# A change to a kernel

A Trainium2 kernel in Tile for eight cores. Each change is traced through the code before it is run; then its result is given, and at the end why.

## The inputs

From the reference program:

~~~python
kernel_name = 'mk_flamingo_gated_d1_seqx_r4_d9bd2f'
~~~

The reference program's inputs, by name, type and shape, before any split over the cores:

~~~text
x: bfloat16 [4, 1024, 256]
ctx_768: bfloat16 [4, 154, 192]
g_xattn: bfloat16 [1]
g_ffn: bfloat16 [1]
L0_xattn_Wq: bfloat16 [256, 1024]
L0_xattn_Wk: bfloat16 [192, 1024]
L0_xattn_Wv: bfloat16 [192, 1024]
L0_xattn_Wo: bfloat16 [1024, 256]
L0_xattn_bo: bfloat16 [256]
L0_ffn_up: bfloat16 [8, 512, 256]
L0_ffn_gate: bfloat16 [8, 512, 256]
L0_ffn_down: bfloat16 [8, 256, 512]
L0_ffn_router: bfloat16 [8, 256]
L0_ffn_w_up_s: bfloat16 [512, 256]
L0_ffn_w_gate_s: bfloat16 [512, 256]
L0_ffn_w_down_s: bfloat16 [256, 512]
~~~

## The kernel

This version passes the check below.

~~~python
import concourse.bass as bass
from concourse import mybir
from concourse.libnrt import PhysicalAddress, get_dma_mask_from_physical, logical_to_physical_core_id
from concourse.masks import make_identity
F32 = mybir.dt.float32
F16 = mybir.dt.float16
BF = mybir.dt.bfloat16
I32 = mybir.dt.int32
ACT = mybir.ActivationFunctionType
ALU = mybir.AluOpType
AX = mybir.AxisListType
EN = mybir.EngineType
PSUM = bass.MemoryType.PSUM
B4 = ("core_a", "core_b")
ALL = ("core_a", "core_b", "hbm")
NS = 1024
def input_shard_spec():
    return {
        "x": (B4, "hbm", None),
        "ctx_768": (B4, None, None),
        "L0_ffn_up": (ALL, None, None),
        "L0_ffn_gate": (ALL, None, None),
        "L0_ffn_down": (ALL, None, None),
        "L0_ffn_w_up_s": (ALL, None),
        "L0_ffn_w_gate_s": (ALL, None),
        "L0_ffn_w_down_s": (ALL, None),
    }
def send_mask(src, dst, node):
    return get_dma_mask_from_physical(logical_to_physical_core_id(src, node), logical_to_physical_core_id(dst, node))
def kernel(tc, ins, outs):
    with tc.manual_schedule(engines={EN.PE, EN.DVE, EN.Activation}):
        _body(tc, ins, outs)
def _body(tc, ins, outs):
    nc = tc.nc
    out = outs[0]
    mm = nc.tensor.matmul
    act = nc.scalar.activation
    V = nc.vector
    groups = [list(range(8))]
    sk = dict(skip_group_check=True)
    with (
        tc.tile_pool(name="cst", bufs=1) as cst,
        tc.tile_pool(name="wrk", bufs=2) as wrk,
        tc.tile_pool(name="acc", bufs=1, space=PSUM) as accp,
        tc.tile_pool(name="ps", bufs=6, space=PSUM) as psp,
    ):
        def PS(shape, dt=F32):
            return psp.tile(shape, dt, name="p1")
        att_cm = tc.tile_pool(name="att", bufs=1)
        att = att_cm.__enter__()
        xt = cst.tile([128, 4, 256], BF, name="xt")
        xsrc = ins["x"][0].rearrange("(p t) d -> p t d", t=4)
        nc.sync.dma_start(out=xt[:, 0:2, :], in_=xsrc[:, 0:2, :])
        nc.scalar.dma_start(out=xt[:, 2:4, :], in_=xsrc[:, 2:4, :])
        wk = att.tile([96, 2, 1024], BF, name="wk")
        nc.scalar.dma_start(out=wk[:], in_=ins["L0_xattn_Wk"].rearrange("(k p) n -> p k n", p=96))
        cm = att.tile([77, 2, 192], BF, name="cm")
        nc.sync.dma_start(out=cm[:], in_=ins["ctx_768"][0].rearrange("(p a) d -> p a d", a=2))
        wq = att.tile([128, 2, 1024], BF, name="wq")
        nc.sync.dma_start(out=wq[:], in_=ins["L0_xattn_Wq"].rearrange("(k p) n -> p k n", p=128))
        gld = att.tile([128, 4, 256], BF, name="gld")
        uld = att.tile([128, 4, 256], BF, name="uld")
        dld = cst.tile([128, 2, 512], BF, name="dld")
        sgu = att.tile([128, 256], BF, name="sgu")
        sdl = att.tile([128, 128], BF, name="sdl")
        wv = att.tile([96, 2, 1024], BF, name="wv")
        nc.sync.dma_start(out=wv[:], in_=ins["L0_xattn_Wv"].rearrange("(k p) n -> p k n", p=96))
        nc.sync.dma_start(out=gld[:], in_=ins["L0_ffn_gate"][0].rearrange("(m p) c -> p m c", p=128))
        nc.sync.dma_start(out=uld[:], in_=ins["L0_ffn_up"][0].rearrange("(m p) c -> p m c", p=128))
        nc.sync.dma_start(out=dld[:], in_=ins["L0_ffn_down"][0].rearrange("(m p) c -> p m c", p=128))
        wo = att.tile([128, 8, 256], BF, name="wo")
        nc.sync.dma_start(out=wo[:], in_=ins["L0_xattn_Wo"].rearrange("(k p) n -> p k n", p=128))
        rt = att.tile([128, 256], BF, name="rt")
        gx = cst.tile([128, 1], BF, name="gx")
        gf = cst.tile([128, 1], BF, name="gf")
        bo = att.tile([1, 256], BF, name="bo")
        nc.scalar.preload_act_table_set("natural_log_exp_and_others")
        eps = cst.tile([128, 1], F32, name="eps")
        V.memset(eps[:], 1e-5)
        warm = att.tile([128, 512], BF, name="warm")
        V.memset(warm[:], 0.0)
        idb = cst.tile([128, 128], BF, name="idb")
        make_identity(nc, idb[:])
        nc.gpsimd.memset(rt[:], 0.0)
        nc.gpsimd.dma_start(out=rt[0:8, :], in_=ins["L0_ffn_router"][:, :])
        nc.gpsimd.dma_start(out=gx[:], in_=ins["g_xattn"][:].unsqueeze(0).partition_broadcast(128))
        nc.gpsimd.dma_start(out=gf[:], in_=ins["g_ffn"][:].unsqueeze(0).partition_broadcast(128))
        nc.gpsimd.dma_start(out=bo[:], in_=ins["L0_xattn_bo"][:].unsqueeze(0))
        idh = cst.tile([128, 128], F16, name="idh")
        def heat(n):
            wps = PS([128, 512])
            for i in range(n):
                mm(wps[:], warm[:, 0:128], warm[:], start=True, stop=True)
        heat(7)
        def layernorm(src, dst, nm, nact, between):
            mv = cst.tile([128, 4, 2], F32, name=nm + "mv")
            sts = [wrk.tile([128, 6], F32, name="%sst%d" % (nm, t)) for t in range(3)]
            ln = cst.tile([128, 4], F32, name=nm + "ln")
            rs = cst.tile([128, 4], F32, name=nm + "rs")
            sq = wrk.tile([128, 256], F32, name="sq")
            sum3 = cst.tile([128, 1], F32, name=nm + "sum")
            nm3 = cst.tile([128, 1], F32, name=nm + "nm")
            nmr = cst.tile([128, 2], F32, name=nm + "nmr")
            def rstd(a, b):
                act(ln[:, a:b], mv[:, a:b, 1], ACT.Ln, bias=eps[:])
                act(rs[:, a:b], ln[:, a:b], ACT.Exp, scale=-0.5)
            def apply(t):
                V.tensor_scalar(dst[:, t, :], src(t), mv[:, t, 0:1], rs[:, t:t + 1], op0=ALU.subtract, op1=ALU.mult)
            if nact:
                V.bn_stats(sts[2][:], src(2))
            act(sq[:], src(3), ACT.Copy, accum_out=sum3[:])
            act(nm3[:], sum3[:], ACT.Copy, scale=-1.0 / 4096)
            for t in range(2):
                V.bn_stats(sts[t][:], src(t))
            for t in range(2):
                V.bn_aggr(mv[:, t, :], sts[t][:])
            if nact == 0:
                rstd(0, 2)
                V.bn_stats(sts[2][:], src(2))
            act(sq[:], src(3), ACT.Square, scale=1.0 / 16, bias=nm3[:], accum_out=mv[:, 3, 1:2])
            V.tensor_scalar(mv[:, 3, 0:1], nm3[:], -16.0, None, op0=ALU.mult)
            V.bn_aggr(mv[:, 2, :], sts[2][:])
            rstd(2 - nact, 4)
            between()
            if nact:
                V.scalar_tensor_tensor(nmr[:], mv[:, 2:4, 0], -1.0, rs[:, 2:4], op0=ALU.mult, op1=ALU.mult)
                for t in range(2, 4):
                    act(dst[:, t, :], src(t), ACT.Identity, scale=rs[:, t:t + 1], bias=nmr[:, t - 2:t - 1])
            for t in range(4 - nact):
                apply(t)
            return rs
        def tanh_g(g, nm):
            e = cst.tile([128, 1], F32, name=nm + "e")
            act(e[:], g[:], ACT.Exp, scale=2.0)
            V.tensor_scalar(e[:], e[:], 1.0, None, op0=ALU.add)
            r = cst.tile([128, 1], F32, name=nm + "r")
            V.reciprocal(r[:], e[:])
            t = cst.tile([128, 1], F32, name=nm)
            V.tensor_scalar(t[:], r[:], -2.0, 1.0, op0=ALU.mult, op1=ALU.add)
            return t
        V.tensor_copy(idh[:], idb[:])
        xln = att.tile([128, 4, 256], F16, name="xln")
        cT = att.tile([96, 2, 160], BF, name="cT")
        nc.gpsimd.memset(cT[:, :, 154:160], 0.0)
        def ctx_T():
            for k in range(2):
                p = PS([96, 2, 78], BF)
                for a in range(2):
                    nc.tensor.transpose(p[:, a, 0:77], cm[:, a, 96 * k:96 * k + 96], idb[0:77, 0:77])
                nc.scalar.copy(cT[:, k, 0:154].rearrange("p (a j) -> p a j", a=2), p[:, :, 0:77])
        layernorm(lambda t: xt[:, t, :], xln, "l1", 0, ctx_T)
        KR = att.tile([128, 8, 32], F16, name="KR")
        nc.gpsimd.memset(KR[:], 0.0)
        Vm = att.tile([128, 16, 65], F16, name="Vm")
        Vr = att.tile([128, 4, 65], F16, name="Vr")
        nc.gpsimd.memset(Vm[:, :, 64:65], 1.0)
        nc.gpsimd.memset(Vr[:], 0.0)
        for q in range(4):
            nc.gpsimd.memset(Vr[32 * q:32 * q + 26, :, 64:65], 1.0)
        nc.gpsimd.dma_start(out=sgu[0:64, :], in_=ins["L0_ffn_w_gate_s"][:, :])
        nc.gpsimd.dma_start(out=sgu[64:128, :], in_=ins["L0_ffn_w_up_s"][:, :])
        for k in range(4):
            nc.gpsimd.dma_start(out=sdl[32 * k:32 * k + 32, :], in_=ins["L0_ffn_w_down_s"][:, 128 * k:128 * k + 128])
        def iota_f(shape, pattern, nm, dt=F32, base=0, mult=0):
            t = cst.tile(shape, dt, name=nm)
            nc.gpsimd.iota(t[:], pattern=pattern, base=base, channel_multiplier=mult,
                           allow_small_or_imprecise_dtypes=True)
            return t
        slot_i = iota_f([128, NS], [[1, NS]], "slot_i", F16)
        part_i = iota_f([128, 8], [[128, 8]], "part_i", mult=1)
        wgt_e = iota_f([128, 4, 8], [[0, 4], [-1, 8]], "wgt_e", base=8)
        thr = iota_f([128, 8, 7], [[0, 8], [64, 7]], "thr", base=64)
        doff = iota_f([128, 8], [[-64, 8]], "doff", base=448 - 1024)
        blk_i = iota_f([1, 8, 8], [[1, 8], [0, 8]], "blk_i")
        e64 = cst.tile([128, 32], F16, name="e64")
        nc.gpsimd.memset(e64[:], 0.0)
        nc.gpsimd.iota(e64[0:1, :], pattern=[[0, 4], [64, 8]], base=0, channel_multiplier=0,
                       allow_small_or_imprecise_dtypes=True)
        upper = cst.tile([128, 128], F16, name="upper")
        ones = cst.tile([128, 128], F16, name="ones")
        below = cst.tile([128, 8, 8], F32, name="below")
        nc.gpsimd.memset(ones[:], 1.0)
        nc.gpsimd.memset(below[:], 1.0)
        nc.gpsimd.affine_select(out=upper[:], in_=ones[:], pattern=[[1, 128]], compare_op=ALU.is_gt, fill=0.0,
                                base=0, channel_multiplier=-1)
        nc.gpsimd.affine_select(out=below[:], in_=below[:], pattern=[[1, 8], [-1, 8]], compare_op=ALU.is_gt, fill=0.0,
                                base=0, channel_multiplier=0)
        heat(3)
        KT = att.tile([128, 8, 128], F16, name="KT")
        xT = att.tile([128, 2, 512], F16, name="xT")
        pr = PS([128, 8, 26])
        def K(n):
            p = PS([128, 4, 128])
            for i in range(4):
                m = 4 * n + i
                for k in range(2):
                    w = wk[:, k, 128 * m:128 * m + 128]
                    mm(p[:, i, :], w, cT[:, k, 0:128], start=(i == 0 and k == 0), stop=k == 1, **sk)
                    mm(pr[:, m, :], w, cT[:, k, 128:154], start=(m == 0 and k == 0), stop=k == 1, **sk)
            nc.scalar.copy(KT[:, 4 * n:4 * n + 4, :], p[:])
        K(0)
        for k in range(2):
            p = PS([128, 512], F16)
            for t in range(4):
                nc.tensor.transpose(p[:, t * 128:(t + 1) * 128], xln[:, t, k * 128:(k + 1) * 128], idh[:])
            V.tensor_copy(xT[:, k, :], p[:])
        K(1)
        V.tensor_copy(KR[:, :, 0:26], pr[:])
        QT = att.tile([128, 8, 512], F16, name="QT")
        O = att.tile([128, 4, 1024], F16, name="O")
        OT = att.tile([128, 8, 512], F16, name="OT")
        rcp = att.tile([128, 16, 4], F32, name="rcp")
        PT = {}
        x2p = [accp.tile([128, 2, 256], F32, name="x2p%d" % h) for h in range(2)]
        def X2(t):
            return x2p[t // 2][:, t % 2, :]
        def Q(m):
            p = PS([128, 512])
            for k in range(2):
                mm(p[:], wq[:, k, 128 * m:128 * m + 128], xT[:, k, :], start=k == 0, stop=k == 1)
            (V.tensor_copy if m in (1, 3, 6) else nc.scalar.copy)(QT[:, m, :], p[:])
        def Sr(g):
            p = PS([128, 512])
            for i in range(2):
                for j in range(2):
                    r, h = slice(64 * j, 64 * j + 64), 2 * i + j
                    mm(p[32 * h:32 * h + 32, :], KR[r, 2 * g + i, :], QT[r, 2 * g + i, :], start=True, stop=True, **sk)
            t = wrk.tile([128, 512], BF, name="PTr")
            act(t[:], p[:], ACT.Exp, scale=0.125)
            PT[g] = [t]
        def Sm(g, pairs=range(2)):
            ps = []
            for i in pairs:
                for j in range(2):
                    p = PS([128, 512])
                    r = slice(64 * j, 64 * j + 64)
                    mm(p[:], KT[r, 2 * g + i, :], QT[r, 2 * g + i, :], start=True, stop=True)
                    ps.append((2 * i + j, p))
            for q, p in ps:
                t = wrk.tile([128, 512], BF, name="PTm%d" % q)
                act(t[:], p[:], ACT.Exp, scale=0.125)
                PT[g].append(t)
        def norm(g, q, p):
            h = 4 * g + q
            V.tensor_tensor(O[:, :, 64 * h:64 * h + 64], p[:, :, 0:64],
                            rcp[:, h, :].unsqueeze(2).broadcast_to([128, 4, 64]), op=ALU.mult)
        def norm_act(g, q, p):
            h = 4 * g + q
            for t in range(4):
                act(O[:, t, 64 * h:64 * h + 64], p[:, t, 0:64], ACT.Copy, scale=rcp[:, h, t:t + 1])
        def AVs(g, q_act=(), sums=None):
            ps = [PS([128, 4, 65]) for q in range(4)]
            for t in range(4):
                for q in range(4):
                    qs = slice(32 * q, 32 * q + 32)
                    mm(ps[q][:, t, :], PT[g][0][qs, 128 * t:128 * t + 128], Vr[qs, g, :], start=t == 0, stop=False,
                       **sk)
            todo = []
            for q in range(4):
                p = ps[q]
                for t in range(4):
                    mm(p[:, t, :], PT[g][1 + q][:, 128 * t:128 * t + 128], Vm[:, 4 * g + q, :], start=False,
                       stop=t == 3, **sk)
                V.reciprocal(rcp[:, 4 * g + q, :], p[:, :, 64])
                if sums and q == 3:
                    sums()
                if q in q_act:
                    norm_act(g, q, p)
                else:
                    todo.append((g, q, p))
                if q and todo and todo[0][1] < q:
                    norm(*todo.pop(0))
            for a in todo:
                norm(*a)
        def T(m, more=None):
            p = PS([128, 512], F16)
            if more:
                more()
            for t in range(4):
                nc.tensor.transpose(p[:, 128 * t:128 * t + 128], O[:, t, 128 * m:128 * m + 128], idh[:])
            (nc.scalar.copy if m in (4, 6) else V.tensor_copy)(OT[:, m, :], p[:])
        def Xin():
            for t in range(4):
                mm(X2(t), idb[:], xt[:, t, :], start=t % 2 == 0, stop=False, **sk)
        def Bias():
            for t in range(4):
                mm(X2(t), ones[:], bos[:], start=False, stop=False, **sk)
        def Wo(m):
            for t in range(4):
                mm(X2(t), OT[:, m, 128 * t:128 * t + 128], wos[:, m, :], start=False, stop=m == 7, **sk)
        def Vproj():
            p = PS([128, 4, 64])
            wvh = wv[:].rearrange("p k (g q d) -> p k g q d", q=4, d=64)
            for k in range(2):
                for q in range(4):
                    mm(p[32 * q:32 * q + 32, :, :], cT[:, k, 128:160], wvh[:, k, :, q, :], start=k == 0, stop=k == 1,
                       **sk)
            V.tensor_copy(Vr[:, :, 0:64], p[:])
            for n in range(2):
                p = PS([128, 512])
                for k in range(2):
                    mm(p[:], cT[:, k, 0:128], wv[:, k, 512 * n:512 * n + 512], start=k == 0, stop=k == 1)
                (nc.scalar.copy if n == 0 else V.tensor_copy)(
                    Vm[:, 8 * n:8 * n + 8, 0:64], p[:].rearrange("p (h d) -> p h d", d=64))
        mineA = att.tile([128, 2432], BF, name="mineA")
        mineB = cst.tile([128, 1024], BF, name="mineB")
        wA = cst.tile([128, 8, 2432], BF, name="wA")
        wB = cst.tile([128, 8, 1024], BF, name="wB")
        res = cst.tile([128, 1024], BF, name="res")
        def trGU(j):
            w = (gld, uld)[j]
            for k in range(2):
                p = PS([128, 512], BF)
                for m in range(4):
                    nc.tensor.transpose(p[:, 128 * m:128 * m + 128], w[:, m, 128 * k:128 * k + 128], idb[:])
                o = (2 * j + k) * 512
                V.tensor_copy(mineA[:, o:o + 512], p[:])
        def trS():
            p = PS([128, 384], BF)
            for k in range(2):
                nc.tensor.transpose(p[:, 128 * k:128 * k + 128], sgu[:, 128 * k:128 * k + 128], idb[:])
            nc.tensor.transpose(p[:, 256:384], sdl[:], idb[:])
            V.tensor_copy(mineA[:, 2048:2432], p[:])
        def trD():
            ps = []
            for hp in range(2):
                p = PS([128, 512], BF)
                for k in range(2):
                    for c in range(2):
                        nc.tensor.transpose(p[:, (2 * k + c) * 128:(2 * k + c) * 128 + 128],
                                            dld[:, c, 128 * (2 * hp + k):128 * (2 * hp + k) + 128], idb[:])
                ps.append(p)
            return ps
        good = att.tile([128, 2, 64], F16, name="good")
        def sums():
            for i, (lim, op) in enumerate(((1e30, ALU.is_lt), (1e-30, ALU.is_gt))):
                nc.gpsimd.tensor_scalar(good[:, i, :], rcp[:].rearrange("p a b -> p (a b)"), lim, None, op0=op)
        ngood = cst.tile([1, 1], I32, name="ngood")
        def count():
            p = PS([128, 128])
            mm(p[:], ones[:], good[:].rearrange("p a b -> p (a b)"), start=True, stop=True)
            with nc.allow_low_precision("sum of 128 whole numbers up to 128"):
                V.tensor_reduce(ngood[:], p[0:1, :], axis=AX.X, op=ALU.add)
        Q(0)
        Q(1)
        Q(2)
        trGU(0)
        Q(3)
        Sr(0)
        Sm(0)
        Vproj()
        tgx = tanh_g(gx, "tgx")
        tgf = tanh_g(gf, "tgf")
        bos = att.tile([128, 256], F16, name="bos")
        nc.gpsimd.memset(bos[:], 0.0)
        nc.gpsimd.tensor_scalar(bos[0:1, :], bo[:], tgx[0:1, :], None, op0=ALU.mult)
        Sr(1)
        Sm(1)
        Xin()
        trGU(1)
        trS()
        Q(4)
        wos = att.tile([128, 8, 256], F16, name="wos")
        act(wos[:, 4:8, :], wo[:, 4:8, :], ACT.Copy, scale=tgx[:])
        AVs(0)
        with tc.collective(replica_groups=groups, shared_outs=[wA[:]], sems=1) as cc:
            i0 = cc.remote_dma_broadcast_einops(wA[:], mineA[:], remote_sem=cc.sems[0], repeat="R p f -> S p R f")
            cc.wait_inc(cc.sems[0], i0, acquire=[wA[:]])
        Q(5)
        V.tensor_scalar(wos[:, 0:4, :], wo[:, 0:4, :], tgx[:], None, op0=ALU.mult)
        Q(7)
        Sr(2)
        Sm(2)
        T(0)
        T(1)
        Q(6)
        AVs(1)
        Sr(3)
        Sm(3)
        Wo(0)
        Wo(1)
        T(2)
        T(3)
        Bias()
        AVs(2, (0,))
        Wo(2)
        Wo(3)
        T(4)
        T(5)
        AVs(3, (0,), sums)
        Wo(4)
        Wo(5)
        Prz = att.tile([128, 128], BF, name="Prz")
        nc.gpsimd.memset(Prz[:], 0.0)
        wS = cst.tile([128, 4, 512], BF, name="wS")
        for j in range(2):
            nc.gpsimd.tensor_copy(wS[:, 2 * j:2 * j + 2, :].rearrange("p k (r f) -> p k r f", f=64),
                                  wA[:, :, 2048:2304].rearrange("p r (k j f) -> p j k r f", k=2, j=2)[:, j])
        T(6)
        rT = cst.tile([128, 2, 8], BF, name="rT")
        p = PS([128, 2, 128], BF)
        for k in range(2):
            nc.tensor.transpose(p[:, k, :], rt[:, 128 * k:128 * k + 128], idb[:])
        V.tensor_copy(rT[:], p[:, :, 0:8])
        count()
        T(7)
        Wo(6)
        Wo(7)
        _, bad = nc.values_load_multi_w_load_instructions(
            ngood[0:1, 0:1], engines=[EN.PE, EN.DVE, EN.Activation, EN.Pool, EN.SP], min_val=0, max_val=16384,
            skip_runtime_bounds_check_because="count of 16384 comparisons")
        with tc.If(bad[0] < 16384, preferred_fallthrough_block=False):
            Kb = att.tile([128, 2, 2, 154], F16, name="Kb")
            Qg = att.tile([128, 2, 512], F16, name="Qg")
            Vg = att.tile([128, 2, 4, 64], F16, name="Vg")
            V.memset(Kb[:], 0.0)
            V.memset(Vg[:], 0.0)
            with tc.For_i(0, 4) as gi:
                V.tensor_copy(Qg[:], QT[:, bass.ds(gi * 2, 2), :])
                for i in range(2):
                    for j in range(2):
                        r = slice(64 * j, 64 * j + 64)
                        V.tensor_copy(Kb[r, i:i + 1, j, 0:128], KT[r, bass.ds(gi * 2 + i, 1), :])
                        V.tensor_copy(Kb[r, i:i + 1, j, 128:154], KR[r, bass.ds(gi * 2 + i, 1), 0:26])
                V.tensor_copy(Vg[:, 0, :, :], Vm[:, bass.ds(gi * 4, 4), 0:64])
                for q in range(4):
                    qs = slice(32 * q, 32 * q + 32)
                    V.tensor_copy(Vg[qs, 1, q:q + 1, :], Vr[qs, bass.ds(gi, 1), 0:64])
                sPTm = att.tile([128, 4, 512], BF, name="sPTm")
                sPTr = att.tile([128, 512], BF, name="sPTr")
                for t in range(4):
                    ts = slice(128 * t, 128 * t + 128)
                    d = att.tile([128, 2, 2, 154], F32, name="sd")
                    mx1 = wrk.tile([128, 2, 2], F32, name="smx1")
                    for i in range(2):
                        ps = PS([128, 2, 154])
                        mm(ps[:], Qg[:, i, ts], Kb[:, i, :, :], start=True, stop=True)
                        V.tensor_reduce(mx1[:, i, :], ps[:], axis=AX.X, op=ALU.max)
                        V.tensor_tensor(d[:, i, :, :], ps[:], mx1[:, i, :].unsqueeze(2).broadcast_to([128, 2, 154]),
                                        op=ALU.subtract)
                    act(d[:], d[:], ACT.Exp, scale=0.125)
                    sm = wrk.tile([128, 2, 2], F32, name="ssm")
                    V.tensor_reduce(sm[:], d[:], axis=AX.X, op=ALU.add)
                    V.reciprocal(sm[:], sm[:])
                    Pm = att.tile([128, 2, 2, 128], BF, name="sPm")
                    V.tensor_tensor(Pm[:], d[:, :, :, 0:128], sm[:].unsqueeze(3).broadcast_to([128, 2, 2, 128]),
                                    op=ALU.mult)
                    V.tensor_tensor(Prz[:].rearrange("p (i j c) -> p i j c", i=2, j=2)[:, :, :, 0:26],
                                    d[:, :, :, 128:154], sm[:].unsqueeze(3).broadcast_to([128, 2, 2, 26]), op=ALU.mult)
                    p = PS([128, 4, 128], BF)
                    for q in range(4):
                        nc.tensor.transpose(p[:, q, :], Pm[:, q // 2, q % 2, :], idb[:])
                    V.tensor_copy(sPTm[:, :, ts], p[:])
                    p = PS([128, 128], BF)
                    nc.tensor.transpose(p[:], Prz[:], idb[:])
                    V.tensor_copy(sPTr[:, ts], p[:])
                for i in range(2):
                    p = PS([128, 512])
                    for j in range(2):
                        h = 2 * i + j
                        mm(p[64 * j:64 * j + 64, :], Vg[:, 1, h, :], sPTr[:], start=True, stop=False, **sk)
                        mm(p[64 * j:64 * j + 64, :], Vg[:, 0, h, :], sPTm[:, h, :], start=False, stop=True, **sk)
                    V.tensor_copy(OT[:, bass.ds(gi * 2 + i, 1), :].rearrange("p a f -> p (a f)"), p[:])
            Xin()
            Bias()
            for m in range(8):
                Wo(m)
        xl2 = cst.tile([128, 4, 256], F16, name="xl2")
        x2T = cst.tile([128, 2, 512], F16, name="x2T")
        heat(3)
        pd = trD()
        heat(4)
        rs2 = layernorm(X2, xl2, "l2", 2, lambda: None)
        for hp in range(2):
            nc.scalar.copy(mineB[:, 512 * hp:512 * hp + 512], pd[hp][:])
        with tc.collective(replica_groups=groups, shared_outs=[wB[:]], sems=1) as cc:
            i1 = cc.remote_dma_broadcast_einops(wB[:], mineB[:], remote_sem=cc.sems[0], repeat="R p f -> S p R f")
            cc.wait_inc(cc.sems[0], i1, acquire=[wB[:]])
        att_cm.__exit__(None, None, None)
        ffn_cm = tc.tile_pool(name="ffn", bufs=1, reuse_waits="tile")
        ffn = ffn_cm.__enter__()
        og = ffn.tile([128, 8, 1024], BF, name="og")
        lg = PS([128, 4, 8])
        hS = ffn.tile([128, 4, 512], BF, name="hS")
        def tr2(h):
            p = PS([128, 2, 256], F16)
            for k in range(2):
                for i in range(2):
                    nc.tensor.transpose(p[:, k, 128 * i:128 * i + 128], xl2[:, 2 * h + i, 128 * k:128 * k + 128], idh[:])
            V.tensor_copy(x2T[:, :, 256 * h:256 * h + 256], p[:])
        def logits(h):
            for t in (2 * h, 2 * h + 1):
                for k in range(2):
                    mm(lg[:, t, :], x2T[:, k, 128 * t:128 * t + 128], rT[:, k, :], start=(t == 0 and k == 0),
                       stop=k == 1, **sk)
        def shared_ug(m, more=None):
            ps = []
            for j in range(2):
                p = PS([128, 512])
                for k in range(2):
                    mm(p[:], wS[:, 2 * j + k, 128 * m:128 * m + 128], x2T[:, k, :], start=k == 0, stop=k == 1)
                ps.append(p)
                if more and j == 0:
                    more()
            sg = wrk.tile([128, 512], BF, name="sgs")
            act(sg[:], ps[0][:], ACT.Silu)
            su = wrk.tile([128, 512], F32, name="sus")
            act(su[:], ps[1][:], ACT.Copy, scale=tgf[:])
            nc.gpsimd.tensor_tensor(hS[:, m, :], sg[:], su[:], op=ALU.mult)
        heat(2)
        tr2(0)
        tr2(1)
        dum = cst.tile([128, 1], F32, name="dum")
        act(dum[:], rs2[:, 3:4], ACT.Silu)
        heat(2)
        logits(0)
        logits(1)
        shared_ug(0)
        mx = cst.tile([128, 4], F32, name="mx")
        V.tensor_reduce(mx[:], lg[:], axis=AX.X, op=ALU.max)
        key = cst.tile([128, 4, 8], F32, name="key")
        V.tensor_tensor(key[:], lg[:], mx[:].unsqueeze(2).broadcast_to([128, 4, 8]), op=ALU.is_equal)
        V.tensor_tensor(key[:], key[:], wgt_e[:], op=ALU.mult)
        km = cst.tile([128, 4], F32, name="km")
        V.tensor_reduce(km[:], key[:], axis=AX.X, op=ALU.max)
        oh = cst.tile([128, 4, 8], F16, name="oh")
        V.tensor_tensor(oh[:], wgt_e[:], km[:].unsqueeze(2).broadcast_to([128, 4, 8]), op=ALU.is_equal)
        rk = PS([128, 2, 5, 8])
        def ranks():
            mm(rk[:, :, 0:4, :], upper[:], oh[:].unsqueeze(1).broadcast_to([128, 2, 4, 8]), start=True, stop=False,
               **sk)
            for t in range(4):
                mm(rk[:, :, t + 1:5, :], ones[:],
                   oh[:, t, :].unsqueeze(1).unsqueeze(1).broadcast_to([128, 2, 4 - t, 8]),
                   start=False, stop=False, **sk)
            mm(rk[:, 1, 0:4, :].rearrange("p t e -> p (t e)"), ones[:], e64[:], start=False, stop=True, **sk)
        shared_ug(1, ranks)
        rk0 = rk[:, 0, 0:4, :]
        rk1 = rk[:, 1, 0:4, :]
        gm = cst.tile([128, 4, 8], F32, name="gm")
        V.tensor_scalar(gm[:], rk0, 64.0, 1024.0, op0=ALU.is_ge, op1=ALU.mult)
        p1 = cst.tile([128, 4, 8], F32, name="pp1")
        V.tensor_tensor(p1[:], gm[:], rk1, op=ALU.add)
        V.tensor_tensor(p1[:], p1[:], oh[:], op=ALU.mult)
        pos0 = cst.tile([128, 4], F32, name="pos0")
        V.tensor_reduce(pos0[:], p1[:], axis=AX.X, op=ALU.add)
        perm = ffn.tile([128, 4, NS], F16, name="perm")
        for a in (0, 256):
            for t in range(4):
                V.tensor_scalar(perm[:, t, a:a + 256], slot_i[:, a:a + 256], pos0[:, t:t + 1], None, op0=ALU.is_equal)
        gt = cst.tile([128, 8, 7], F32, name="gt")
        V.tensor_tensor(gt[:], rk[:, 0, 4, :].unsqueeze(2).broadcast_to([128, 8, 7]), thr[:], op=ALU.is_gt)
        nblk = cst.tile([128, 8], F32, name="nblk")
        V.tensor_reduce(nblk[:], gt[:], axis=AX.X, op=ALU.add)
        bm = cst.tile([128, 8, 8], F32, name="bm")
        V.tensor_tensor(bm[:], below[:], nblk[:].unsqueeze(1).broadcast_to([128, 8, 8]), op=ALU.mult)
        gmo = cst.tile([128, 4, 8], F32, name="gmo")
        V.scalar_tensor_tensor(gmo[:], rk0, 64.0, oh[:], op0=ALU.is_ge, op1=ALU.mult)
        base = cst.tile([128, 8], F32, name="base")
        V.tensor_reduce(base[:], bm[:], axis=AX.X, op=ALU.add)
        bo8 = cst.tile([128, 8], F32, name="bo8")
        V.scalar_tensor_tensor(bo8[:], base[:], 64.0, doff[:], op0=ALU.mult, op1=ALU.add)
        p3 = cst.tile([128, 4, 8], F32, name="pp3")
        V.tensor_tensor(p3[:], gmo[:], bo8[:].unsqueeze(1).broadcast_to([128, 4, 8]), op=ALU.mult)
        pos1 = cst.tile([128, 4], F32, name="pos1")
        V.tensor_reduce(pos1[:], p3[:], axis=AX.X, op=ALU.add)
        pos = cst.tile([128, 4], F32, name="pos")
        V.tensor_tensor(pos[:], pos0[:], pos1[:], op=ALU.add)
        end = cst.tile([1, 8], F32, name="end")
        V.tensor_tensor(end[:], base[0:1, :], nblk[0:1, :], op=ALU.add)
        le = cst.tile([1, 8, 8], F32, name="le")
        V.tensor_tensor(le[:], end[:].unsqueeze(1).broadcast_to([1, 8, 8]), blk_i[:], op=ALU.is_le)
        eid = cst.tile([1, 8], F32, name="eid")
        V.tensor_reduce(eid[:], le[:], axis=AX.X, op=ALU.add)
        reg = cst.tile([1, 9], I32, name="reg")
        V.tensor_scalar(reg[:, 0:8], eid[:], 7.0, None, op0=ALU.min)
        V.tensor_copy(reg[:, 8:9], end[:, 7:8])
        dg = ffn.tile([128, 4, 128], F16, name="dg")
        for t in range(4):
            V.tensor_scalar(dg[:, t, :], idh[:], pos[:, t:t + 1], None, op0=ALU.mult)
        for t in range(4):
            V.tensor_scalar(perm[:, t, 512:1024], slot_i[:, 512:1024], pos[:, t:t + 1], None, op0=ALU.is_equal)
        _, eids = nc.values_load_multi_w_load_instructions(
            reg[0:1, 0:8], engines=[EN.SP, EN.Pool], min_val=0, max_val=7,
            skip_runtime_bounds_check_because="clamped to 0..7 when computed")
        wX = ffn.tile([128, 6, 3072], BF, name="wX")
        def copy_weights(c, eng):
            f = nc.gpsimd.tensor_copy if eng == 0 else nc.sync.dma_start
            f(wX[:, c % 6:c % 6 + 1, 0:2048], wA[:, bass.ds(eids[c], 1), 0:2048])
            f(wX[:, c % 6:c % 6 + 1, 2048:3072], wB[:, bass.ds(eids[c], 1), :])
        for c in range(5):
            copy_weights(c, c % 3)
        shared_ug(2)
        xs = ffn.tile([128, 2, NS], F16, name="xs")
        ys = ffn.tile([128, 8, 256], BF, name="ys")
        posr = ffn.tile([128, 512], F16, name="posr")
        permT = ffn.tile([128, 8, 512], BF, name="permT")
        def gather(a, b):
            for k in range(2):
                p = PS([128, b - a])
                for t in range(4):
                    mm(p[:], xl2[:, t, 128 * k:128 * k + 128], perm[:, t, a:b], start=t == 0, stop=t == 3)
                (nc.scalar.copy if k == 0 or a < 512 else V.tensor_copy)(xs[:, k, a:b], p[:])
        def pair_ug(s, w1, half=range(2)):
            hs = []
            for i in half:
                c = 128 * s + 64 * i
                p = PS([128, 2, 4, 64])
                for j in range(2):
                    for m in range(4):
                        for k in range(2):
                            mm(p[:, j, m, :], w1(i, (2 * j + k) * 512 + 128 * m), xs[:, k, c:c + 64],
                               start=(j == 0 and m == 0 and k == 0), stop=k == 1, **sk)
                sg = wrk.tile([128, 4, 64], BF, name="sg%d" % i)
                act(sg[:], p[:, 0], ACT.Silu)
                hT = ffn.tile([128, 4, 64], BF, name="hT%d%d" % (i, s % 4))
                V.tensor_tensor(hT[:], sg[:], p[:, 1], op=ALU.mult)
                hs.append(hT)
            return hs
        def pair_down(s, hs, w2, half=range(2)):
            p = PS([128, 256])
            for k in range(4):
                for i in half:
                    mm(p[64 * i:64 * i + 64, :], hs[i - half[0]][:, k, :], w2(i, 256 * k), start=k == 0, stop=k == 3,
                       **sk)
            r = slice(64 * half[0], 64 * half[-1] + 64)
            if s % 2:
                V.tensor_scalar(ys[r, s, :], p[r, :], tgf[r, :], None, op0=ALU.mult)
            else:
                act(ys[r, s, :], p[r, :], ACT.Copy, scale=tgf[r, :])
        def w1(s):
            if s < 4:
                return lambda i, o: wA[:, 2 * s + i, o:o + 128]
            return lambda i, o: wX[:, (2 * s + i - 8) % 6, o:o + 128]
        def w2(s):
            if s < 4:
                return lambda i, o: wB[:, 2 * s + i, o:o + 256]
            return lambda i, o: wX[:, (2 * s + i - 8) % 6, 2048 + o:2048 + o + 256]
        def scatter(s, t):
            mm(X2(t), permT[:, s, 128 * t:128 * t + 128], ys[:, s, :], start=False, stop=False, **sk)
        gather(0, 256)
        gather(256, 512)
        shared_ug(3)
        def mk_permT(s):
            V.tensor_scalar(permT[:, s, :], posr[:], part_i[:, s:s + 1], None, op0=ALU.is_equal)
        def shared_down(t):
            for k in range(4):
                mm(X2(t), hS[:, k, 128 * t:128 * t + 128], wA[:, :, 2304 + 32 * k:2336 + 32 * k],
                   start=False, stop=False, **sk)
        lo, hi = range(1), range(1, 2)
        nc.gpsimd.memset(ys[64:128, 6, :], 0.0)
        hs = {}
        for s in range(6):
            if s == 3:
                gather(512, 832)
            hs[s] = pair_ug(s, w1(s))
            if s == 1:
                p = PS([128, 512])
                mm(p[:], ones[:], dg[:].rearrange("p t f -> p (t f)"), start=True, stop=True)
                nc.scalar.copy(posr[:], p[:])
            if s == 3:
                for c in range(3):
                    pair_down(c, hs[c], w2(c))
            if s > 1:
                mk_permT(s - 2)
        hs[6] = pair_ug(6, w1(6), lo)
        _, nbs = nc.values_load_multi_w_load_instructions(
            reg[0:1, 8:9], engines=[EN.PE, EN.DVE, EN.Activation, EN.SP], min_val=0, max_val=7,
            skip_runtime_bounds_check_because="at most 7 blocks of 64 beyond the first of 512 tokens")
        for c in range(3, 6):
            pair_down(c, hs[c], w2(c))
            mk_permT(c + 1)
        pair_down(6, hs[6], w2(6), lo)
        with tc.If(nbs[0] > 5, preferred_fallthrough_block=False):
            for c in range(5, 8):
                copy_weights(c, 1)
            gather(832, 1024)
            mk_permT(7)
            hb = pair_ug(6, w1(6), hi)
            hs[7] = pair_ug(7, w1(7))
            pair_down(6, hb, w2(6), hi)
            pair_down(7, hs[7], w2(7))
            for t in range(4):
                scatter(7, t)
        order = (0, 2, 1, 3)
        for t in order:
            shared_down(t)
            for s in range(7):
                scatter(s, t)
            (V.tensor_copy if t < 2 else nc.scalar.copy)(res[:, 256 * t:256 * t + 256], X2(t))
        of = out[:, :, :].flatten().rearrange("(r p t f) -> p r t f", r=8, p=128, t=4)
        ogt = og[:].rearrange("p r (t f) -> p r t f", t=4)
        with tc.collective(replica_groups=groups, shared_outs=[og[:]], sems=4) as cc:
            for arm in tc.SwitchCoreId([EN.Pool], n=128):
                rank = arm.logical % 8
                if rank == 0:
                    cc.wait_entry_barrier(synchronizes=[og[:]])
                    total = 0
                    for r in range(1, 8):
                        total += bin(send_mask(arm.logical + r, arm.logical, arm.node_id_4)).count("1")
                    for t in order:
                        cc.wait_inc(cc.sems[t], total, acquire=[ogt[:, :, t, :]])
                else:
                    to = PhysicalAddress.from_phys(logical_to_physical_core_id(arm.logical - rank, arm.node_id_4),
                                                   node_id=arm.node_id_4)
                    for t in order:
                        cc.remote_dma(ogt[:, rank, t, :], res[:, 256 * t:256 * t + 256], remote_sem=cc.sems[t],
                                      pid=to.pnc, routing_id=to.rid,
                                      dma_engine_mask=send_mask(arm.logical, arm.logical - rank, arm.node_id_4))
        pid = nc.sync.partition_id()
        with tc.If(pid < 1):
            for t in order:
                nc.sync.dma_start(out=of[:, 0, t, :], in_=res[:, 256 * t:256 * t + 256])
                nc.sync.dma_start(out=of[:, 1:8, t, :], in_=ogt[:, 1:8, t, :])
        ffn_cm.__exit__(None, None, None)
~~~

## The check

Each version is built for the chip and then run in the instruction-level simulator with its race detector on. The run must end, and the outputs must be finite and agree with the reference within bounds. A version can fail by a data race, a semaphore race, a deadlock, NaN or inf, wrong values, a read of memory that it has not written, or a refusal by the build. The simulator fills memory that was never written with NaN and refuses most reads of bytes that still belong to an earlier tile. Tile gives a tile its slot at its first write; tiles of one tag take their slots in the order in which the code first writes them, while other ready work may be reordered; a deadlock over slots is found when the kernel is built.

## Change 1, to the kernel above

~~~diff
--- before.py
+++ after.py
@@ -370,18 +370,18 @@
         V.tensor_scalar(wos[:, 0:4, :], wo[:, 0:4, :], tgx[:], None, op0=ALU.mult)
         Q(7)
         Sr(2)
+        Bias()
         Sm(2)
         T(0)
         T(1)
         Q(6)
+        Wo(0)
         AVs(1)
         Sr(3)
         Sm(3)
-        Wo(0)
         Wo(1)
         T(2)
         T(3)
-        Bias()
         AVs(2, (0,))
         Wo(2)
         Wo(3)
@@ -389,7 +389,7 @@
         T(5)
         AVs(3, (0,), sums)
         Wo(4)
-        Wo(5)
+        pd = trD()
         Prz = att.tile([128, 128], BF, name="Prz")
         nc.gpsimd.memset(Prz[:], 0.0)
         wS = cst.tile([128, 4, 512], BF, name="wS")
@@ -404,8 +404,10 @@
         V.tensor_copy(rT[:], p[:, :, 0:8])
         count()
         T(7)
-        Wo(6)
-        Wo(7)
+        for hp in range(2):
+            nc.scalar.copy(mineB[:, 512 * hp:512 * hp + 512], pd[hp][:])
+        for m in (5, 6, 7):
+            Wo(m)
         _, bad = nc.values_load_multi_w_load_instructions(
             ngood[0:1, 0:1], engines=[EN.PE, EN.DVE, EN.Activation, EN.Pool, EN.SP], min_val=0, max_val=16384,
             skip_runtime_bounds_check_because="count of 16384 comparisons")
@@ -467,12 +469,8 @@
                 Wo(m)
         xl2 = cst.tile([128, 4, 256], F16, name="xl2")
         x2T = cst.tile([128, 2, 512], F16, name="x2T")
-        heat(3)
-        pd = trD()
-        heat(4)
+        heat(9)
         rs2 = layernorm(X2, xl2, "l2", 2, lambda: None)
-        for hp in range(2):
-            nc.scalar.copy(mineB[:, 512 * hp:512 * hp + 512], pd[hp][:])
         with tc.collective(replica_groups=groups, shared_outs=[wB[:]], sems=1) as cc:
             i1 = cc.remote_dma_broadcast_einops(wB[:], mineB[:], remote_sem=cc.sems[0], repeat="R p f -> S p R f")
             cc.wait_inc(cc.sems[0], i1, acquire=[wB[:]])
~~~

### Trace

1. The diff, hunk by hunk.
- Hunk 1: `Bias()` moves from after `T(3)` to between `Sr(2)` and `Sm(2)`; `Wo(0)` moves from after `Sm(3)` to before `AVs(1)`. Touched: x2p banks, `bos`, `ones`, `OT[:,0]`, `wos[:,0]`.
- Hunk 2: `Wo(5)` leaves its place and `pd = trD()` takes it: two tiles of tag `p1`, reading `dld` and `idb`.
- Hunk 3: the ACT copies of `pd` into `mineB` come after `T(7)`, then `Wo(5)`, `Wo(6)`, `Wo(7)`.
- Hunk 4: `heat(3)`, `trD`, `heat(4)` become `heat(9)`; the late `mineB` copies go.

2. Does the early `Bias()` meet an opened accumulator? `Xin()` runs after `Sm(1)` and uses `start=t % 2 == 0`, so t=0 and t=2 clear the two banks and t=1, t=3 write fresh columns. `Bias` uses `start=False` afterwards and adds. The Trainium skill says MATMULs complete in program order, so the clear precedes the adds. No other `start=True` enters x2p before the fallback, whose own `Xin()` reopens both banks.

3. Are the operands of `Bias` written? `bos` gets a memset of all 128 rows, then row 0 from `bo` and `tgx`, all traced before `Sr(1)`. `ones` is memset before `heat(3)`. Both are F16. PE now waits for Pool earlier, which raises a question: can Pool be blocked on PE work behind `Bias`? The `bos` ops need only `tanh_g` results and the `bo` load. The `mineA` broadcast needs `trGU(1)` and `trS()`, and these precede `Bias` on PE on every core. The `good` comparisons need `AVs(3)`, so they are not ready before `bos`. No cycle.

4. `Wo(0)` before `AVs(1)`: it reads `OT[:, 0, :]`, written by the DVE copy of `T(0)`, and `wos[:, 0, :]`, written by the DVE op after `Q(5)`. Both come earlier on DVE than the norms of `AVs(1)`. `T(0)` reads columns 0 to 127 of `O`, heads 0 and 1, finished by `AVs(0)`. `Wo(0)` takes no `p1` slot. Closed by `T(0)` standing above it.

5. Can holding `pd` exhaust the six `p1` slots? Before it come `T(4)`, `T(5)` and four `AVs(3)` tiles. `pd[0]` and `pd[1]` can reuse the slots of `T(4)` (ACT copy) and `T(5)` (DVE copy). Next, `T(6)`, the `rT` transpose, `count` and `T(7)` can reuse the four `AVs(3)` slots. Their last readers are `norm_act` for q=0 and DVE norms for q=1 to 3, all issued earlier. That is six tiles with `pd` still held, and no seventh is requested before the `pd` copies. `heat(9)` is the next in normal flow and can take `pd[0]`'s slot after its copy.

6. Engine orders round that window. PE: `Wo(4)`, `trD`, `T(6)`, `rT`, `count`, `T(7)`, `Wo(5..7)`. ACT: `norm_act(3,0)`, copy of `T(6)`, two `pd` copies. DVE: the `AVs(3)` norms, `rT`, the count reduction, copy of `T(7)`. The `pd` copies wait only for `trD`; `Wo(6)` waits for the ACT copy ahead of them; `Wo(7)` waits for DVE. Every arrow points backwards in the code, so no deadlock arises.

7. Data of `trD`: `dld` is loaded in the opening block and `idb` is made there. Each `pd` tile is 128 by 512 BF, 1024 bytes, with four transposes at columns 0, 128, 256, 384, all written before the copy. ACT reading BF from PSUM into SBUF is legal by the Trainium skill.

8. Order of `Wo(5)`: all eight m still run once: 0 to 4, then 5, 6, 7, with `stop` on m=7. `OT[:,5]` comes from `T(5)`, well above. The sum has the same terms.

9. `mineB` now crosses the `tc.If`. It is a `cst` tile with its own space, and nothing in the fallback writes it. Fallback PSUM tiles come after the `pd` copies, so no live `p1` data sits across the branch. The broadcast into `wB` stays after the branch and reads `mineB` with a tracked dependency on both ACT copies.

10. `heat(9)` takes one slot and reads `warm`, still in the open `att` pool. Its output is never read. The `layernorm` on x2p still follows `Wo(7)` or the fallback. No late use of `pd` remains.

11. Weighing: no fault found. The riskiest piece is `pd` held across four further `p1` tiles. It fits exactly in six slots, and `nc.scalar.copy(mineB[...], pd[hp][:])` frees it before the next allocation. The forecast is a pass.

Verdict before the run: it passes the check (chance of passing: 93 in 100).

### Result

The version passed the check.

## Why change 1 passed

A near version deadlocked:

~~~text
concourse.bass_interp.DeadlockException: Deadlock detected!
Tile p1_841 (needed by I-805, BassTileConditionalBlock from kernel.py::412) is waiting for a slot of tag 'p1' (without tag= or offset=, a tile's tag is its name) of pool 'ps' (bufs=6); only 2 of that tag's slots are held (by p1_751, p1_756), but this control-flow block can't start until as many are free as its body uses.
If the tiles on a line above must be live at the same time, raise bufs= for their tag or give some of them another tag.
Core 0, ins I-998, InstMatmult from kernel.py::93 deadlocked waiting for instruction I-805, BassTileConditionalBlock from kernel.py::412 to start in instruction I-998
[cut]
~~~

From that version to this one:

~~~diff
--- before.py
+++ after.py
@@ -405,4 +405,6 @@
         count()
         T(7)
+        for hp in range(2):
+            nc.scalar.copy(mineB[:, 512 * hp:512 * hp + 512], pd[hp][:])
         for m in (5, 6, 7):
             Wo(m)
@@ -470,6 +472,4 @@
         heat(9)
         rs2 = layernorm(X2, xl2, "l2", 2, lambda: None)
-        for hp in range(2):
-            nc.scalar.copy(mineB[:, 512 * hp:512 * hp + 512], pd[hp][:])
         with tc.collective(replica_groups=groups, shared_outs=[wB[:]], sems=1) as cc:
             i1 = cc.remote_dma_broadcast_einops(wB[:], mineB[:], remote_sem=cc.sems[0], repeat="R p f -> S p R f")
~~~

The riskiest part is `pd`: two tiles of tag `p1`, written by `trD()` before `tc.If(bad[0] < 16384, ...)`. The message gives the rule for this block: it cannot start until as many slots of tag `p1` are free as its body uses. The fallback body takes `p1` tiles through `PS`. The pool has `bufs=6`.

In the near version the `nc.scalar.copy(mineB[...], pd[hp][:])` loop stood after the `If`, behind `heat(9)` and `layernorm`. Two slots stayed held, by the two `pd` tiles (p1_751 and p1_756): every other `p1` tile written before the `If` has its last reader before it. Four were free, and the block needed more. The copies could not run first, because they follow the block in the code and `tc.manual_schedule` keeps ACT's instructions and the `If` in the written order. A later matmul, I-998 (likely in `heat(9)`), then waited for the block I-805 to start.

The passing version moves the loop between `T(7)` and the last `Wo` calls. The copies wait only for transposes issued earlier on PE and for earlier ACT work, so both slots come free before the block. `mineB` lies in `cst`, so it crosses the branch without any `p1` slot. The kernel before the change was protected by calling `trD()` only after the `If`.

The moved `Bias()` and `Wo(0)` stay after `Xin()` and after their operands' writers.

On a chip. No chip run of this version is shown, and a pass in the simulator leaves that open.

The trace in hindsight. The forecast was right. Step 9 decided it: with the `pd` copies ahead of the branch, "no live `p1` data sits across the branch". Step 5's count of six holds: two `pd` tiles, then `T(6)`, the router transpose, `count` and `T(7)`. 

The trace did not state the block-entry rule. Steps 5 and 11 weighed `pd` mainly against the four tiles before the branch, whereas the near version's message shows that the block's own demand is what the four slots left free by two held ones cannot meet. The pass settles, in the simulator, the doubts over early `Bias()` and `Wo(0)`.

To carry over. When a PSUM tile's production is moved ahead of a `tc.If` whose body allocates from the same tag and does not use that tile, check that its last reader also moves ahead of the block, or that as many slots stay free as the body uses (or raise `bufs=` or give the tile another tag): here the block could not start with two of the six slots held.
